# A change to a kernel

A Trainium2 kernel in raw Bass. Each change is traced through the code before it is run; then its result is given, and at the end why.

## The inputs

From the reference program:

~~~python
kernel_name = 'mk_vit_tower_d1_tok_img512_r4_c966cf'
~~~

The reference program's inputs, by name, type and shape:

~~~text
x: float32 [64, 3, 224, 224]
L0_tok_W: float32 [128, 2352]
L0_tok_b: float32 [128]
L0_tok_class_token: float32 [1, 128]
L0_tok_pos_embed: float32 [65, 128]
L0_attn_Wq: float32 [128, 128]
L0_attn_bq: float32 [128]
L0_attn_Wk: float32 [128, 128]
L0_attn_bk: float32 [128]
L0_attn_Wv: float32 [128, 128]
L0_attn_bv: float32 [128]
L0_attn_Wo: float32 [128, 128]
L0_attn_bo: float32 [128]
L0_ffn_ln_scale: float32 [128]
L0_ffn_ln_bias: float32 [128]
L0_ffn_shared_in_w: float32 [512, 128]
L0_ffn_shared_out_w: float32 [128, 256]
L0_ffn_shared_out_b: float32 [128]
L0_ffn_expert_in_w: float32 [512, 128]
L0_ffn_expert_out_weight: float32 [8, 128, 256]
L0_ffn_expert_out_bias: float32 [8, 128]
L0_ffn_group_gate_w: float32 [2, 128]
L0_ffn_expert_gate_w: float32 [8, 128]
L0_ffn_group_bias: float32 [2]
L0_ffn_expert_bias: float32 [8]
~~~

## The kernel

This version passes the check below. Parts that the changes do not touch are left out, as marked.

~~~python
from contextlib import ExitStack
import numpy as np
import concourse.bass as bass
from concourse import mybir
F32 = mybir.dt.float32
F32R = mybir.dt.float32r
ALU = mybir.AluOpType
ACT = mybir.ActivationFunctionType
AX = mybir.AxisListType
IMAGES, CHANNELS, SIDE, GRID = 64, 3, 224, 8
PATCH = SIDE // GRID
NPATCH = GRID * GRID
SEQ = NPATCH + 1
D = 128
IN_D = CHANNELS * PATCH * PATCH
NMAIN = IN_D // 128
NTAIL = IN_D - NMAIN * 128
GROUP_IMAGES = 8
GROUPS = IMAGES // GROUP_IMAGES
TOK = GROUP_IMAGES * NPATCH
TILES = TOK // 128
HEADS, DH = 8, 16
HP = HEADS // 2
H = 256
HC = H // 128
EXPERTS, EG = 8, 4
# ... lines 27 to 32 stand in the diff
NCONST = 312
def shape_constants():
# ... lines 35 to 38 left out
    i, j = np.meshgrid(np.arange(EG), np.arange(EG), indexing="ij")
    c[:, C_TRI:C_TRI + 16] = (j < i).reshape(1, 16)
    c[:, C_THR:C_THR + EG] = np.arange(EG)[None] - 1
# ... lines 42 to 49 left out
        self.sem = ctx.enter_context(nc.semaphore(name))
        self.per = per
def need(engine, event, g, k=None):
    value = event.per * g + (event.per if k is None else k)
    if isinstance(value, int) and value <= 0:
        return
    engine.wait_ge(event.sem, value)
def vit_tower(nc, A, out):
    ctx = ExitStack()
    with ctx:
# ... lines 60 to 63 left out
        def ev(name, per=1):
            return Event(ctx, nc, name, per)
        const = sb("const", [128, NCONST])
        w_patch = sb("w_patch", [128, NMAIN, D])
        w_patch_tail = sb("w_patch_tail", [NTAIL, D])
        tok_b = sb("tok_b", [128, 1])
        pos_t = sb("pos_t", [128, NPATCH])
        wq = sb("wq", [128, D])
        wk = sb("wk", [128, D])
        wv = sb("wv", [128, D])
        wo = sb("wo", [128, D])
        bk_col = sb("bk_col", [128, 1])
        bv_col = sb("bv_col", [128, 1])
        bq_row = sb("bq_row", [128, D])
        ln_scale = sb("ln_scale", [128, 1])
        ln_bias = sb("ln_bias", [128, 1])
        w_in_lo = sb("w_in_lo", [128, 2, 2 * H], F32R)
        w_in_hi = sb("w_in_hi", [128, 2, 2 * H], F32R)
        w_gate = sb("w_gate", [128, NGATE])
        gate_b = sb("gate_b", [128, NGATE])
        w_sout = sb("w_sout", [128, HC, D])
        w_eout_lo = sb("w_eout_lo", [128, HC, EXPERTS, D], F32R)
        w_eout_hi = sb("w_eout_hi", [128, HC, EXPERTS, D], F32R)
        out_bias = sb("out_bias", [EXPERTS + 1, D])
# ... lines 88 to 120 left out
        h2 = [sb(f"h2_{i}", [128, TOK]) for i in range(2)]
# ... lines 122 to 145 left out
        count_t = sb("count_t", [EXPERTS + 1, TOK])
        silu = [sb(f"silu{i}", [128, TOK]) for i in range(2)]
        hidden = sb("hidden", [128, HC, TOK])
        hidden_hi = sb("hidden_hi", [128, HC, TOK], F32R)
        hidden_lo = sb("hidden_lo", [128, HC, TOK], F32R)
        prod = [sb(f"prod{i}", [128, 2, EG * D]) for i in range(2)]
# ... lines 152 to 155 left out
        (bk_row, bo_row, cls_row, pos0_row, h_cls, hn_cls, hn_cls_t, q_cls_raw, q_cls, k_cls_raw, k_cls, qn_cls, v_cls,
         cc_mul) = free[:14]
        w_in_raw, w_eout_raw = silu, prod
# ... lines 159 to 187 left out
        B0 = ps("B0", [128, 512])
        B1 = ps("B1", [128, 512])
# ... lines 190 to 196 stand in the diff
        acc_full, hT_done = ev("acc_full"), ev("hT_done")
        nat_full, nat_done = ev("nat_full"), ev("nat_done")
        bn1_done, mv1_step = ev("bn1_done", TILES), ev("mv1_step", 6)
        var1_done, rstd1_done = ev("var1_done"), ev("rstd1_done")
        hn_done, hnt_full, hnt_done = ev("hn_done", TILES), ev("hnt_full"), ev("hnt_done")
# ... lines 202 to 209 left out
        pt_full, pt_done, pv_full = ev("pt_full", TILES), ev("pt_done", TILES), ev("pv_full", TILES)
        pcls_done, acls_done = ev("pcls_done", 2), ev("acls_done", 4)
        o1_done, attn_done = ev("o1_done", 4), ev("attn_done", 8)
        ot_full, ot_done, y_full = ev("ot_full"), ev("ot_done"), ev("y_full")
        hbo_done, h2_done = ev("hbo_done"), ev("h2_done")
        bn2_done, mv2_step = ev("bn2_done", TILES), ev("mv2_step", 6)
        var2_done, rstd2_done = ev("var2_done"), ev("rstd2_done")
        z_done, zt_full, zt_done = ev("z_done", TILES), ev("zt_full"), ev("zt_done", 2)
        zlo_done = ev("zlo_done")
        hhi_done, hlo_done = ev("hhi_done", HC), ev("hlo_done", HC)
        whi_done, wlo_done = ev("whi_done", 0), ev("wlo_done", 0)
# ... lines 221 to 229 left out
        pool_init = ev("pool_init", 0)
        hcls_step, cpow_step = ev("hcls_step", 0), ev("cpow_step", 0)
# ... lines 232 to 256 stand in the diff
            with engine.Fori(2, GROUPS - 3, 2) as g:
                body(g, 0)
# ... lines 259 to 261 left out
        def has_next(g):
            return not (isinstance(g, int) and g == GROUPS - 1)
        def has_last(g):
            return not (isinstance(g, int) and g == 0)
# ... lines 266 to 274 left out
        def _(sp):
            def load_x(g):
                for i, (a, b) in enumerate(PIECES):
                    need(sp, x_used, g - 1, i + 1)
                    src = A["x_main"][bass.ds(g, 1), :, a:b, :].rearrange("g p j t -> (g p) j t")
                    sp.dma_start(x_main[:, a:b, :], src).then_inc(x_in[i].sem, 16)
                need(sp, acc_full, g - 1)
                src = A["x_tail"][bass.ds(g, 1), :, :].rearrange("g p t -> (g p) t")
                sp.dma_start(x_tail[:, :], src).then_inc(x_in[-1].sem, 16)
            def store(g):
                need(sp, yout_done, g)
# ... lines 286 to 301 stand in the diff
            sp.dma_start(out[:, 0, :], y_out[0:IMAGES, 0:D]).then_inc(stored.sem, 16)
            sp.wait_ge(stored.sem, 32 * GROUPS + 16)
        @block.tensor
        def _(pe):
            mm = nc.tensor.matmul
            def transposes(dst, tiles, rows=128):
                for t, src in enumerate(tiles):
                    last = nc.tensor.transpose(dst[0:rows, t * 128:(t + 1) * 128], src, ident)
                return last
            def patch(g, j0, j1):
                if j0 == 0:
                    need(pe, hT_done, g - 1)
                for j in range(j0, j1):
# ... lines 315 to 320 stand in the diff
                            last.then_inc(x_used.sem, 1)
                    else:
                        need(pe, x_in[-1], g)
                        mm(acc[:, :], w_patch_tail[:, :], x_tail[:, :], start=False, stop=True)\
# ... lines 325 to 340 stand in the diff
            def k_sums(g):
                need(pe, kt_done, g)
# ... lines 343 to 346 left out
            def v_proj(g):
                need(pe, qraw_done, g)
                for t in range(TILES):
                    last = mm(B0[:, t * D:(t + 1) * D], hn_t[:, t * 128:(t + 1) * 128], wv[:, :], start=True, stop=True)
# ... lines 351 to 355 left out
            def score(g, p):
                if p == 0:
                    need(pe, q_done, g)
                    if has_last(g):
# ... lines 360 to 367 left out
            def prob_transpose(g, p):
                need(pe, exp_done, g, 2 * p + 2)
                dst = prob_bank(p)
                if p == 0:
                    need(pe, v_done, g)
                elif p == 1:
                    need(pe, q_done, g)
                else:
                    need(pe, pt_done, g, (1, 3)[p - 2])
                transposes(dst, [probs[p % 2][:, hp, :] for hp in range(HP)]).then_inc(pt_full.sem, 1)
            def prob_v(g, p):
                need(pe, pt_done, g, p + 1)
# ... lines 380 to 382 left out
                elif p == 2:
# ... lines 384 to 389 left out
            def attn_transpose(g):
                need(pe, attn_done, g)
                need(pe, pt_done, g, 2)
                if has_last(g):
                    need(pe, cnt_done, g - 1)
                transposes(B1, [attn_nat[:, t].rearrange("p h e d -> p (h e d)") for t in range(TILES)])\
                    .then_inc(ot_full.sem, 1)
# ... lines 397 to 408 stand in the diff
                need(pe, prod_done, g - 1)
                for t in range(tiles):
                    last = mm(C0[0:rows, t * NGATE:(t + 1) * NGATE], z_t[:, t * 128:t * 128 + rows], w_gate[:, :],
                              start=True, stop=True)
                last.then_inc(g_full.sem, 1)
            def ffn_in(g, k, n):
# ... lines 415 to 419 left out
                elif k == 1 and isinstance(g, int) and g == GROUPS:
                    need(pe, hid_done, g - 1)
                elif k == 1:
# ... lines 423 to 426 left out
                for bank, first, full in ((a_bank, c * 128, ina_full), (b_bank, H + c * 128, inb_full)):
                    cols = slice(first, first + 128)
                    mm(bank[:, 0:n], w_in_hi[:, net, cols], z_hi[:, 0:n], start=True, stop=False)
                    mm(bank[:, 0:n], w_in_hi[:, net, cols], z_lo[:, 0:n], start=False, stop=False)
                    mm(bank[:, 0:n], w_in_lo[:, net, cols], z_hi[:, 0:n], start=False, stop=True)\
                        .then_inc(full.sem, 1)
            def counts(g, tiles, rows):
                need(pe, count_done, g)
                if isinstance(g, int) and g >= GROUPS - 1:
                    need(pe, zt_done, g)
                else:
                    need(pe, pt_done, g + 1, 2)
                for t in range(tiles):
                    last = nc.tensor.transpose(B1[0:EXPERTS + 1, t * 128:t * 128 + rows], count[0:rows, t, :],
                                               ident[0:rows, 0:rows])
                last.then_inc(cnt_full.sem, 1)
            def shared_out(g, t, rows, final):
# ... lines 444 to 447 left out
                dst = C0[0:rows, t * D:(t + 1) * D]
                for c in range(HC):
                    mm(dst, hidden[:, c, cols], w_sout[:, c, :], start=(c == 0), stop=False)
                last = mm(dst, count_t[:, cols], out_bias[:, :], start=False, stop=True)
                if final:
                    last.then_inc(sh_full.sem, 1)
            def expert(g, u, rows):
                t, half = u // 2, u % 2
                if u == 1:
                    need(pe, ysh_done, g)
                elif u >= 2:
                    need(pe, prod_done, g, u - 1)
                if u == 0:
                    need(pe, hlo_done, g)
                dst = (C1, C0)[half]
                cols = slice(t * 128, t * 128 + rows)
                for c in range(HC):
                    w_hi, w_lo = (w[:, c, half * EG:(half + 1) * EG, :].rearrange("p e d -> p (e d)")
                                  for w in (w_eout_hi, w_eout_lo))
                    h_hi, h_lo = hidden_hi[:, c, cols], hidden_lo[:, c, cols]
                    mm(dst[0:rows, :], h_hi, w_hi, start=(c == 0), stop=False)
# ... lines 469 to 495 stand in the diff
                    gates(g - 1, TILES, 128)
                k_sums(g)
                v_proj(g)
                if last:
                    if isinstance(g, int) and g == 1:
                        pe.wait_ge(wlo_done.sem, 4)
# ... lines 502 to 506 left out
                    ffn_in(g - 1, 3, TOK)
                fill(0, 1)
# ... lines 509 to 560 stand in the diff
            L = GROUPS - 1
            gates(L, TILES, 128)
            need(pe, cscore_done, L)
# ... lines 564 to 567 left out
            ffn_in(L, 0, TOK)
            ffn_in(L, 1, TOK)
            ffn_in(L, 2, TOK)
            ffn_in(L, 3, TOK)
# ... lines 572 to 576 left out
            counts(L, TILES, 128)
            for t in range(TILES):
                shared_out(L, t, 128, t == TILES - 1)
            for u in range(6):
                expert(L, u, 128)
# ... lines 582 to 585 left out
            for pair in range(IMAGES // 2):
                last = mm(O[:, 2 * pair:2 * pair + 2], tc_pv[:, pair, :], const[:, C_B2:C_B2 + 2],
                          start=False, stop=(pair == IMAGES // 2 - 1), skip_group_check=True)
            last.then_inc(tpe.sem, 1)
            expert(L, 6, 128)
            pe.wait_ge(tact.sem, 4)
            mm(B0[0:IMAGES, 0:D], tc_attn_t[:, :], wo[:, :], start=True, stop=True).then_inc(tpe.sem, 1)
            expert(L, 7, 128)
# ... lines 594 to 601 left out
            expert(GROUPS, 0, IMAGES)
            expert(GROUPS, 1, IMAGES)
        @block.scalar
        def _(act):
            def go(dst, src, func=ACT.Copy, **kw):
                return nc.scalar.activation(dst, src, func, **kw)
            def natural(g, par):
                need(act, nat_full, g)
                need(act, h2_done, g - 2)
                go(h_nat[par][:, :], B0[:, :]).then_inc(nat_done.sem, 1)
            def normed_t(g):
                need(act, hnt_full, g)
                go(hn_t[:, :], B1[:, :]).then_inc(hnt_done.sem, 1)
            def k_plain(g):
                need(act, k_full, g)
                go(k_t[:, :], B1[:, :], ACT.Relu, bias=bk_col[:, 0:1]).then_inc(kt_done.sem, 1)
            def q_masked(g):
                need(act, qt_full, g)
                for e in range(2):
                    go(q_mask[:, :, e, :], B1[:, :].rearrange("p (b n) -> p b n", n=NPATCH),
                       scale=const[:, C_PAR + e:C_PAR + e + 1]).then_inc(q_done.sem, 1)
# ... lines 623 to 628 left out
            def k_blocks(g):
                need(act, k_full, g)
                for hp in range(HP):
                    r = slice(32 * hp, 32 * hp + 32)
                    go(k_bd[r, :, hp, 0:NPATCH], B1[r, :].rearrange("p (b m) -> p b m", m=NPATCH), ACT.Relu,
                       bias=bk_col[r, 0:1])\
                        .then_inc(kbd_done.sem, 1)
            def exps(g, p):
# ... lines 637 to 640 left out
                go(probs[p % 2][:, :, :].rearrange("p h (b m) -> p h b m", b=2),
                   shift[p % 2][:, :, :, 0:NPATCH].rearrange("p b h m -> p h b m"), ACT.Exp).then_inc(exp_done.sem, 1)
                go(exp_cls[:, p], shift[p % 2][:, :, :, NPATCH].rearrange("p b h -> p h b"), ACT.Exp)\
                    .then_inc(exp_done.sem, 1)
            def probs_out(g, p):
                need(act, pt_full, g, p + 1)
                if p >= 2:
                    need(act, pv_full, g, p - 1)
                go(probs_t[p % 2][:, :], prob_bank(p)[:, :]).then_inc(pt_done.sem, 1)
            def attn_out(g):
                need(act, ot_full, g)
                go(attn_t[:, :], B1[:, :]).then_inc(ot_done.sem, 1)
            def z_out(g, n):
                need(act, zt_full, g)
                need(act, inb_full, g - 1)
                for dst in (z_hi, z_t):
                    go(dst[:, 0:n], B1[:, 0:n], ACT.Identity, scale=ln_scale[:, 0:1], bias=ln_bias[:, 0:1])\
                        .then_inc(zt_done.sem, 1)
            def hidden_high(g, c, n):
                need(act, hid_done, g, HC + c + 1)
                go(hidden_hi[:, c, 0:n], silu[c][:, 0:n]).then_inc(hhi_done.sem, 1)
            def route_exp(g, tiles, rows):
                need(act, shift_done, g)
                go(e_exp[0:rows, 0:2 * tiles, :], e_shift[0:rows, 0:2 * tiles, :], ACT.Exp).then_inc(rexp_done.sem, 1)
            def silus(g, k, n):
# ... lines 666 to 669 left out
                    need(act, hlo_done, g - 1, k + 1)
                go(silu[k % 2][:, 0:n], ffn_banks(k)[0][:, 0:n], ACT.Silu).then_inc(silu_done.sem, 1)
# ... lines 672 to 684 stand in the diff
            act.wait_ge(pool_init.sem, POOL_INIT)
            act.wait_ge(cact.sem, 3)
            for hp in range(HP):
# ... lines 688 to 693 stand in the diff
                k_plain(g)
                k_blocks(g)
# ... lines 696 to 702 left out
                    silus(g - 1, 3, TOK)
                exps(g, 0)
# ... lines 705 to 721 stand in the diff
                probs_out(g, 2)
                if last:
                    counts_out(g - 1, TOK)
                probs_out(g, 3)
# ... lines 726 to 734 stand in the diff
            act.wait_ge(tdve.sem, 4)
            go(tc_exp[:, :, :], tc_shift[:, :, :], ACT.Exp).then_inc(tact.sem, 1)
            go(tc_cc_exp[:, :], tc_cc[:, :], ACT.Exp).then_inc(tact.sem, 1)
            for k in range(4):
                silus(L, k, TOK)
            act.wait_ge(tpe.sem, 2)
            go(tc_prob_t[:, :], B0[:, 0:256]).then_inc(tact.sem, 1)
            hidden_high(L, 0, TOK)
            hidden_high(L, 1, TOK)
            counts_out(L, TOK)
            act.wait_ge(tpe.sem, 3)
            go(tc_attn_t[:, :], O[:, 0:IMAGES]).then_inc(tact.sem, 1)
# ... lines 747 to 750 left out
            hidden_high(GROUPS, 0, IMAGES)
            hidden_high(GROUPS, 1, IMAGES)
            counts_out(GROUPS, IMAGES)
        @block.vector
        def _(dve):
            v = nc.vector
            def bcast(ap, n):
                return ap.unsqueeze(len(ap.shape)).to_broadcast(list(ap.shape) + [n])
            def moments(src, stats, m, var, scale, offset, bn_done, step, var_done, g, tiles, rows):
                r, T = slice(0, rows), slice(0, tiles)
                for t in range(tiles):
                    v.bn_stats(stats[r, t, :], src[r, t * 128:(t + 1) * 128]).then_inc(bn_done.sem, 1)
                need(dve, bn_done, g, tiles)
                v.tensor_tensor(m[r, 1, T], stats[r, T, 1], stats[r, T, 4], ALU.add).then_inc(step.sem, 1)
                v.tensor_tensor(m[r, 2, T], stats[r, T, 1], stats[r, T, 4], ALU.subtract).then_inc(step.sem, 1)
# ... lines 766 to 774 left out
            def normalise(dst, src, mv, rstd, done, tiles, rows):
                for t in range(tiles):
                    v.tensor_scalar(dst[0:rows, t * 128:(t + 1) * 128], src[0:rows, t * 128:(t + 1) * 128],
                                    mv[0:rows, 0, t:t + 1], rstd[0:rows, t:t + 1], ALU.subtract, ALU.mult)\
                        .then_inc(done.sem, 1)
            def tokens(g):
                need(dve, acc_full, g)
                v.scalar_tensor_tensor(h_t[:, :].rearrange("p (b n) -> p b n", n=NPATCH),
                                       acc[:, :].rearrange("p (b n) -> p b n", n=NPATCH), tok_b[:, 0:1],
                                       pos_t[:, :].unsqueeze(1).to_broadcast([128, GROUP_IMAGES, NPATCH]),
                                       ALU.add, ALU.mult).then_inc(hT_done.sem, 1)
# ... lines 786 to 842 left out
            def attn_sum(g, half):
# ... lines 844 to 848 left out
                dst = attn_nat[:, 2 * half:2 * half + 2].rearrange("p a h e d -> p (a h) e d")
# ... lines 850 to 854 left out
            def residual(g, par):
                need(dve, y_full, g)
                need(dve, hbo_done, g)
                v.tensor_tensor(h2[par][:, :], B0[:, :], h_nat[par][:, :], ALU.add).then_inc(h2_done.sem, 1)
            def norm2(g, src, tiles, rows):
                need(dve, h2_done, g)
                moments(src, stats2, mv2, var2, 1.0 + LN_EPS, LN_EPS * LN_EPS, bn2_done, mv2_step, var2_done, g, tiles,
                        rows)
                need(dve, rstd2_done, g)
                normalise(z_nat, src, mv2, rstd2, z_done, tiles, rows)
            def logits(g, tiles, rows):
# ... lines 866 to 870 left out
                v.tensor_tensor(e_logit[r, 0:S].rearrange("p (t a) e -> p t (a e)", a=2), gates_ps[:, :, 2:NGATE],
                                gb[:, :, 2:NGATE], ALU.add).then_inc(route_step.sem, 1)
# ... lines 873 to 901 left out
            def weights(g, tiles, rows):
# ... lines 903 to 912 left out
                chained(v.tensor_tensor(e_keep[r, 0:T], ex, count[r, 0:T, 0:EXPERTS], ALU.mult))
                chained(v.tensor_tensor(e_group[r, 0:T].rearrange("p t (a e) -> p t a e", e=EG),
                                        e_exp[r, 0:S].rearrange("p (t a) e -> p t a e", a=2), bcast(g_sel[r, 0:T], EG),
# ... lines 916 to 921 left out
                v.tensor_tensor(comb[r, 0:T], e_keep[r, 0:T], bcast(e_den[r, 3, 0:T], EXPERTS), ALU.mult)\
                    .then_inc(comb_done.sem, 1)
                assert n == route_step.per, n
            def hidden_mul(g, k, n):
# ... lines 926 to 928 left out
                dst = silu[c] if net else hidden[:, c]
                v.tensor_tensor(dst[:, 0:n], silu[k % 2][:, 0:n], ffn_banks(k)[1][:, 0:n], ALU.mult)\
                    .then_inc(hid_done.sem, 1)
            def shared_add(g, src, tiles, rows):
                need(dve, sh_full, g)
                need(dve, stored, g - 1)
                v.tensor_tensor(y_out[0:rows, 0:tiles * D], C0[0:rows, 0:tiles * D], src[0:rows, 0:tiles * D], ALU.add)\
                    .then_inc(ysh_done.sem, 1)
            def weigh(g, u, rows):
                t, half = u // 2, u % 2
                need(dve, e_full, g, u + 1)
                if u == 0:
                    need(dve, comb_done, g)
                if half == 0:
                    if t >= 2:
                        need(dve, tree_done, g, t - 1)
                    else:
                        need(dve, tree_done, g - 1, t + 3)
                src = (C1, C0)[half]
                v.tensor_tensor(prod[t % 2][0:rows, half, :].rearrange("p (e d) -> p e d", d=D),
                                src[0:rows, :].rearrange("p (e d) -> p e d", d=D),
                                bcast(comb[0:rows, t, half * EG:(half + 1) * EG], D), ALU.mult).then_inc(prod_done.sem, 1)
            def output(g, tiles, rows):
                need(dve, ysh_done, g)
                need(dve, tree_done, g, tiles)
# ... lines 954 to 960 stand in the diff
            v.bn_stats(cls_stats[:, :], h_cls[:, :]).then_inc(hcls_step.sem, 1)
            dve.wait_ge(hcls_step.sem, 2)
            v.bn_aggr(cls_mv[:, :], cls_stats[:, :]).then_inc(hcls_step.sem, 1)
            dve.wait_ge(cpow_step.sem, 2)
            dve.wait_ge(hcls_step.sem, 3)
            v.tensor_scalar(hn_cls[:, :], h_cls[:, :], cls_mv[:, 0:1], cls_rstd[:, 0:1], ALU.subtract, ALU.mult)\
                .then_inc(hcls_step.sem, 1)
            tokens(0)
            dve.wait_ge(cpe.sem, 2)
            v.tensor_tensor(q_cls_raw[:, :], O[:, 0:128], bq_row[:, :], ALU.add).then_inc(cdve.sem, 1)
            v.tensor_tensor(k_cls_raw[:, :], O[:, 128:256], bk_row[:, :], ALU.add).then_inc(cdve.sem, 1)
            dve.wait_ge(cdve.sem, 3)
            v.tensor_scalar(q_cls[:, :], q_cls_raw[:, :], 0.0, None, ALU.max).then_inc(cdve.sem, 1)
# ... lines 974 to 986 left out
            v.tensor_tensor(bo2[:, :], O[:, 384:512], bo_row[:, :], ALU.add).then_inc(cdve.sem, 1)
# ... lines 988 to 993 left out
            v.tensor_tensor(v_cls_rows[:, :], v_cls[:, :], const[:, C_HMASK:C_HMASK + 128], ALU.mult)\
# ... lines 995 to 1000 left out
            v.tensor_tensor(cc_pick[:, :], cc_row[:, :], const[:, C_HROW:C_HROW + 8], ALU.mult).then_inc(cdve.sem, 1)
            dve.wait_ge(cdve.sem, 18)
            dve.wait_ge(cact.sem, 3)
            v.tensor_scalar(k_sel[:, HEADS:16], const[:, C_HEAD:C_HEAD + HEADS], qn_cls_t[:, 0:1], None, ALU.mult)\
                .then_inc(cdve.sem, 1)
            v.tensor_reduce(cc_col[:, :], cc_pick[:, :], AX.X, ALU.add).then_inc(cdve.sem, 1)
            norm1(0, 0)
            def body(g, par):
                nxt, last = has_next(g), has_last(g)
                q_add(g)
# ... lines 1011 to 1016 stand in the diff
                    hidden_mul(g - 1, 2, TOK)
# ... lines 1018 to 1029 left out
                row_sums(g, 2)
                attn_sum(g, 0)
# ... lines 1032 to 1058 stand in the diff
            dve.wait_ge(tpe.sem, 1)
            s = O[:, 0:256].rearrange("p (a m) -> p a m", m=NPATCH)
# ... lines 1061 to 1064 left out
            v.tensor_tensor(tc_shift[:, :, :], s, bcast(tc_max[:, :], NPATCH), ALU.subtract).then_inc(tdve.sem, 1)
            v.tensor_scalar(tc_cc[:, :], tc_max[:, :], -1.0, cc_col[:, 0:1], ALU.mult, ALU.add).then_inc(tdve.sem, 1)
            hidden_mul(L, 0, TOK)
# ... lines 1068 to 1076 left out
            for half in range(2):
                v.tensor_tensor(tc_pcc_bd[:, half],
                                tc_pcc[:, 2 * half:2 * half + 2].unsqueeze(1).to_broadcast([128, 16, 2]),
                                bcast(const[:, C_PMASK:C_PMASK + 16], 2), ALU.mult).then_inc(tdve.sem, 1)
            v.tensor_tensor(tc_prob[:, :, :], tc_exp[:, :, :], bcast(tc_sum[:, 2, :], NPATCH), ALU.mult)\
                .then_inc(tdve.sem, 1)
            hidden_mul(L, 1, TOK)
            hidden_mul(L, 2, TOK)
            hidden_mul(L, 3, TOK)
# ... lines 1086 to 1090 left out
            shared_add(L, h2[1], TILES, 128)
            weigh(L, 0, 128)
            weigh(L, 1, 128)
# ... lines 1094 to 1098 left out
            for u in range(2, 7):
                weigh(L, u, 128)
            dve.wait_ge(tpe.sem, 4)
            v.tensor_tensor(h2[0][0:IMAGES, 0:D], B0[0:IMAGES, 0:D], h_cls_bo[0:IMAGES, :], ALU.add)\
                .then_inc(h2_done.sem, 1)
            norm2(GROUPS, h2[0], 1, IMAGES)
            weigh(L, 7, 128)
            output(L, TILES, 128)
# ... lines 1107 to 1111 left out
            shared_add(GROUPS, h2[0], 1, IMAGES)
            weigh(GROUPS, 0, IMAGES)
            weigh(GROUPS, 1, IMAGES)
            output(GROUPS, 1, IMAGES)
        @block.gpsimd
        def _(pool):
            q = nc.gpsimd
            def norm_scale1(g):
                need(pool, var1_done, g)
                q.tensor_tensor(rstd1[:, :], var1[:, :], neg_half[:, :], ALU.pow).then_inc(rstd1_done.sem, 1)
# ... lines 1122 to 1125 left out
            def bias_residual(g, par):
                need(pool, nat_done, g)
                need(pool, hn_done, g)
                q.tensor_tensor(h_nat[par][:, :].rearrange("p (t d) -> p t d", d=D),
                                h_nat[par][:, :].rearrange("p (t d) -> p t d", d=D),
                                bo2[:, :].unsqueeze(1).to_broadcast([128, TILES, D]), ALU.add).then_inc(hbo_done.sem, 1)
            def class_value(g, half):
# ... lines 1133 to 1138 left out
                for a in range(2):
                    q.tensor_tensor(attn_cls[half][:, a],
# ... lines 1141 to 1146 stand in the diff
                q.tensor_tensor(z_lo[:, 0:n], z_t[:, 0:n], z_hi[:, 0:n].bitcast(F32), ALU.subtract)\
                    .then_inc(zlo_done.sem, 1)
            def hidden_low(g, c, n):
                need(pool, hhi_done, g, c + 1)
                q.tensor_tensor(hidden_lo[:, c, 0:n], silu[c][:, 0:n],
                                hidden_hi[:, c, 0:n].bitcast(F32), ALU.subtract).then_inc(hlo_done.sem, 1)
            def expert_sum(g, t, rows):
                need(pool, prod_done, g, 2 * t + 2)
                r, p = slice(0, rows), prod[t % 2]
                q.tensor_tensor(p[r, 0, :], p[r, 0, :], p[r, 1, :], ALU.add).then_inc(tree1_done.sem, 1)
                need(pool, tree1_done, g, t + 1)
                q.tensor_tensor(p[r, 0, 0:2 * D], p[r, 0, 0:2 * D], p[r, 0, 2 * D:4 * D], ALU.add)\
                    .then_inc(tree2_done.sem, 1)
                need(pool, tree2_done, g, t + 1)
                if t == 0:
                    need(pool, yout_done, g - 1)
                q.tensor_tensor(routed[r, t, :], p[r, 0, 0:D], p[r, 0, D:2 * D], ALU.add)\
                    .then_inc(tree_done.sem, 1)
# ... lines 1165 to 1173 left out
            norm_scale1(0)
            pool.wait_ge(cdve.sem, 16)
            def body(g, par):
                nxt, last = has_next(g), has_last(g)
                if last:
                    z_low(g - 1, TOK)
                bias_residual(g, par)
# ... lines 1181 to 1209 stand in the diff
            pool.wait_ge(tact.sem, 3)
            q.tensor_tensor(tc_pv[64:128, :, :].rearrange("p a (h e d) -> p (a h) e d", e=2, d=DH),
                            v_bd[64:128, :, :, 1, :].rearrange("p a h (e d) -> p (a h) e d", e=2),
                            tc_prob_t[64:128, :].rearrange("p (a e) -> p a e", e=2).unsqueeze(3)
                            .to_broadcast([64, 128, 2, DH]), ALU.mult).then_inc(tpool.sem, 1)
            pool.wait_ge(tpool.sem, 1)
            hidden_low(L, 0, TOK)
            hidden_low(L, 1, TOK)
            expert_sum(L, 0, 128)
            expert_sum(L, 1, 128)
            expert_sum(L, 2, 128)
            norm_scale2(GROUPS, 1, IMAGES)
            expert_sum(L, 3, 128)
# ... lines 1223 to 1225 left out
            expert_sum(GROUPS, 0, IMAGES)
OUT_SHAPE = (IMAGES, SEQ, D)
def kernel(x, L0_tok_W, L0_tok_b, L0_tok_class_token, L0_tok_pos_embed, L0_attn_Wq, L0_attn_bq, L0_attn_Wk,
# ... lines 1229 to 1237 left out
    main = NMAIN * 128
# ... lines 1239 to 1245 left out
    layouts = {
        "x_main": xg[:, :main].reshape(GROUPS, NMAIN, 128, TOK).transpose(0, 2, 1, 3),
        "x_tail": xg[:, main:],
        "w_patch": wp[:main].reshape(NMAIN, 128, D).transpose(1, 0, 2),
        "w_patch_tail": wp[main:],
        "tok_b": col(L0_tok_b), "pos_t": pos[1:].T, "pos0_row": pos[0:1], "cls_row": L0_tok_class_token,
        "wq": t(L0_attn_Wq), "wk": t(L0_attn_Wk), "wv": t(L0_attn_Wv), "wo": t(L0_attn_Wo),
# ... lines 1253 to 1265 left out
    arrays, A = {}, {}
    for name, a in layouts.items():
        a = np.ascontiguousarray(a)
        arrays[f"in_{name}"] = a
        A[name] = nc.dram_tensor(f"in_{name}", a.shape, mybir.dt.from_np(a.dtype), kind="ExternalInput").ap()
# ... lines 1271 to 1274 left out
~~~

## The check

Each version is built for the chip and then run in the instruction-level simulator with its race detector on. The run must end, and the outputs must be finite and agree with the reference within bounds. A version can fail by a data race, a semaphore race, a deadlock, NaN or inf, wrong values, a read of memory that it has not written, or a refusal by the build. The simulator fills memory that was never written with NaN and refuses most reads of bytes that still belong to an earlier tile. The race detector takes semaphore waits and drains, with what follows from them, as order. Queue order serves between TensorE's matmuls and transposes, except in the row-tile case below; on another engine it does not order a compute instruction's write after an earlier compute instruction's read, whatever the distance. It also counts as data races, when nothing orders them, two engines on one PSUM bank and 32-partition quadrant, reads included; two matmuls from different row tiles of one tiling mode into one bank and quadrant; and two Pool instructions in which different Q7 cores both read or both write the same 16 partitions, the cores being counted from each operand's start partition. A wait on an engine's compute instruction covers its earlier compute instructions. Most reads of SBUF or PSUM bytes last written under another tensor's name are refused, padding included.

## Change 1, to the kernel above

~~~diff
--- before.py
+++ after.py
@@ -27,6 +27,7 @@
 NGATE = 2 + EXPERTS
 ATTN_EPS = 1e-6
 LN_EPS = 1e-5
+AHEAD = 6
 PIECES = [(j, j + 3) for j in range(0, NMAIN, 3)]
 C_ID, C_PAR, C_TRI, C_THR, C_HROW, C_HMASK, C_PMASK = 0, 128, 130, 146, 150, 158, 286
 C_B2, C_HEAD = 302, 304
@@ -190,7 +191,8 @@
         O = ps("O", [128, 512])
         C0 = ps("C0", [128, 512])
         C1 = ps("C1", [128, 512])
-        w_first, w_rest = ev("w_first", 0), ev("w_rest", 0)
+        w_piece = [ev(f"w_piece{i}", 0) for i in range(len(PIECES))]
+        w_first, w_row, w_ffn = ev("w_first", 0), ev("w_row", 0), ev("w_ffn", 0)
         x_in = [ev(f"x_in{i}", 16) for i in range(len(PIECES) + 1)]
         x_used = ev("x_used", len(PIECES))
         stored = ev("stored", 32)
@@ -232,25 +234,23 @@
         cpe, cact, cdve = ev("cpe", 0), ev("cact", 0), ev("cdve", 0)
         tpe, tact, tdve, tpool = ev("tpe", 0), ev("tact", 0), ev("tdve", 0), ev("tpool", 0)
         POOL_INIT = 4
-        first_loads = [(w_patch[:, :, :], A["w_patch"]), (w_patch_tail[:, :], A["w_patch_tail"]),
-                       (tok_b[:, :], A["tok_b"]), (pos_t[:, :], A["pos_t"]), (const[:, :], A["const"])]
-        rest_loads = [(wq[:, :], A["wq"]), (wk[:, :], A["wk"]), (wv[:, :], A["wv"]), (wo[:, :], A["wo"]),
-                      (bk_col[:, :], A["bk_col"]), (bv_col[:, :], A["bv_col"]),
-                      (bq_row[:, :], A["bq_row"].to_broadcast([128, D])),
-                      (bk_row[:, :], A["bk_row"].to_broadcast([128, D])),
-                      (bo_row[:, :], A["bo_row"].to_broadcast([128, D])),
-                      (cls_row[:, :], A["cls_row"].to_broadcast([128, D])),
-                      (pos0_row[:, :], A["pos0_row"].to_broadcast([128, D])),
-                      (ln_scale[:, :], A["ln_scale"]), (ln_bias[:, :], A["ln_bias"]),
-                      (w_in_raw[0][:, :], A["w_in"][:, 0]), (w_in_raw[1][:, :], A["w_in"][:, 1]),
-                       (w_gate[:, 0:2], A["w_gate_g"]), (w_gate[:, 2:NGATE], A["w_gate_e"]),
-                      (gate_b[:, 0:2], A["gate_b_g"].to_broadcast([128, 2])),
-                      (gate_b[:, 2:NGATE], A["gate_b_e"].to_broadcast([128, EXPERTS])),
-                      (w_sout[:, :, :], A["w_sout"]),
-                      (w_eout_raw[0][:, :, :], A["w_eout"][:, 0].rearrange("p (a e) d -> p a (e d)", e=EG)),
-                      (w_eout_raw[1][:, :, :], A["w_eout"][:, 1].rearrange("p (a e) d -> p a (e d)", e=EG)),
-                      (out_bias[0:EXPERTS, :], A["expert_bias"]), (out_bias[EXPERTS:EXPERTS + 1, :], A["shared_bias"])]
-        FIRST, REST = 16 * len(first_loads), 16 * len(rest_loads)
+        first_loads = [(w_patch_tail[:, :], A["w_patch_tail"]), (tok_b[:, :], A["tok_b"]), (pos_t[:, :], A["pos_t"]),
+                       (const[:, :], A["const"])]
+        row_loads = [(cls_row, A["cls_row"].to_broadcast([128, D])), (pos0_row, A["pos0_row"].to_broadcast([128, D])),
+                     (wq[:, :], A["wq"]), (wk[:, :], A["wk"]), (wv[:, :], A["wv"]), (wo[:, :], A["wo"]),
+                     (bq_row[:, :], A["bq_row"].to_broadcast([128, D])), (bk_row, A["bk_row"].to_broadcast([128, D])),
+                     (bo_row, A["bo_row"].to_broadcast([128, D])),
+                     (bk_col[:, :], A["bk_col"]), (bv_col[:, :], A["bv_col"]),
+                     (ln_scale[:, :], A["ln_scale"]), (ln_bias[:, :], A["ln_bias"])]
+        ffn_loads = [(w_in_raw[0][:, :], A["w_in"][:, 0]), (w_in_raw[1][:, :], A["w_in"][:, 1]),
+                     (w_eout_raw[0][:, :, :], A["w_eout"][:, 0].rearrange("p (a e) d -> p a (e d)", e=EG)),
+                     (w_eout_raw[1][:, :, :], A["w_eout"][:, 1].rearrange("p (a e) d -> p a (e d)", e=EG)),
+                     (w_gate[:, 0:2], A["w_gate_g"]), (w_gate[:, 2:NGATE], A["w_gate_e"]),
+                     (gate_b[:, 0:2], A["gate_b_g"].to_broadcast([128, 2])),
+                     (gate_b[:, 2:NGATE], A["gate_b_e"].to_broadcast([128, EXPERTS])),
+                     (w_sout[:, :, :], A["w_sout"]),
+                     (out_bias[0:EXPERTS, :], A["expert_bias"]), (out_bias[EXPERTS:EXPERTS + 1, :], A["shared_bias"])]
+        FIRST, ROW, FFN = 16 * len(first_loads), 16 * len(row_loads), 16 * len(ffn_loads)
         def groups(engine, body):
             body(0, 0)
             body(1, 1)
@@ -286,16 +286,15 @@
                 for b2 in range(2):
                     sp.dma_start(out_rows(g, b2), y_out[64 * b2:64 * b2 + 64, :].rearrange("n (t d) -> n t d", d=D))\
                         .then_inc(stored.sem, 16)
-            for dst, src in first_loads[:1]:
-                sp.dma_start(dst, src).then_inc(w_first.sem, 16)
             load_x(0)
-            for dst, src in rest_loads[14:]:
-                sp.dma_start(dst, src).then_inc(w_rest.sem, 16)
             def body(g, par):
                 if has_next(g):
                     load_x(g + 1)
                 if has_last(g):
                     store(g - 1)
+                else:
+                    for dst, src in ffn_loads:
+                        sp.dma_start(dst, src).then_inc(w_ffn.sem, 16)
             groups(sp, body)
             store(GROUPS - 1)
             need(sp, yout_done, GROUPS)
@@ -315,6 +314,8 @@
                     for i, (a, _) in enumerate(PIECES):
                         if j == a:
                             need(pe, x_in[i], g)
+                            if isinstance(g, int) and g == 0:
+                                pe.wait_ge(w_piece[i].sem, 16)
                     if j < NMAIN:
                         last = mm(acc[:, :], w_patch[:, j, :], x_main[:, j, :], start=(j == 0), stop=False)
                         if any(j == b - 1 for _, b in PIECES):
@@ -325,16 +326,18 @@
                             .then_inc(acc_full.sem, 1)
             def to_natural(g):
                 need(pe, hT_done, g)
-                need(pe, h2_done, g - 1)
+                need(pe, pt_done, g - 1)
                 transposes(B0, [h_t[:, t * 128:(t + 1) * 128] for t in range(TILES)]).then_inc(nat_full.sem, 1)
             def normed_t(g):
                 need(pe, hn_done, g)
-                need(pe, zt_done, g - 1)
+                need(pe, ot_done, g - 1)
                 transposes(B1, [hn_nat[:, t * 128:(t + 1) * 128] for t in range(TILES)]).then_inc(hnt_full.sem, 1)
             def k_proj(g):
                 need(pe, hnt_done, g)
+                need(pe, zt_done, g - 1)
                 mm(B1[:, :], wk[:, :], hn_t[:, :], start=True, stop=True).then_inc(k_full.sem, 1)
             def q_proj(g):
+                need(pe, h2_done, g - 1)
                 for t in range(TILES):
                     last = mm(B0[:, t * D:(t + 1) * D], hn_t[:, t * 128:(t + 1) * 128], wq[:, :], start=True, stop=True)
                 last.then_inc(q_full.sem, 1)
@@ -397,12 +400,16 @@
             def out_proj(g):
                 need(pe, ot_done, g)
                 need(pe, pt_done, g)
+                if has_next(g):
+                    need(pe, nat_done, g + 1)
                 for t in range(TILES):
                     last = mm(B0[:, t * D:(t + 1) * D], attn_t[:, t * 128:(t + 1) * 128], wo[:, :],
                               start=True, stop=True)
                 last.then_inc(y_full.sem, 1)
             def z_transpose(g):
                 need(pe, z_done, g)
+                if has_next(g):
+                    need(pe, hnt_done, g + 1)
                 transposes(B1, [z_nat[:, t * 128:(t + 1) * 128] for t in range(TILES)]).then_inc(zt_full.sem, 1)
             def gates(g, tiles, rows):
                 need(pe, zt_done, g)
@@ -469,27 +476,32 @@
                     mm(dst[0:rows, :], h_hi, w_lo, start=False, stop=False)
                     last = mm(dst[0:rows, :], h_lo, w_hi, start=False, stop=(c == HC - 1))
                 last.then_inc(e_full.sem, 1)
+            patch(0, 0, 9)
             pe.wait_ge(w_first.sem, FIRST)
-            patch(0, 0, NMAIN + 1)
-            pe.wait_ge(w_rest.sem, REST)
+            pe.wait_ge(w_row.sem, ROW)
             pe.wait_ge(hcls_step.sem, 4)
             nc.tensor.transpose(B1[:, 0:128], hn_cls[:, :], ident).then_inc(cpe.sem, 1)
+            patch(0, 9, 11)
             pe.wait_ge(cact.sem, 1)
             mm(O[:, 0:128], hn_cls_t[:, :], wq[:, :], start=True, stop=True)
             mm(O[:, 128:256], hn_cls_t[:, :], wk[:, :], start=True, stop=True)
             mm(O[:, 256:384], hn_cls_t[:, :], wv[:, :], start=True, stop=True)
             mm(O[:, 384:512], bv_col[:, 0:1].to_broadcast([128, 128]), wo[:, :], start=True, stop=True)\
                 .then_inc(cpe.sem, 1)
-            to_natural(0)
+            patch(0, 11, 15)
             pe.wait_ge(cdve.sem, 9)
             nc.tensor.transpose(C0[:, 0:128], k_cls[:, :], ident)
             nc.tensor.transpose(C0[:, 128:256], qn_cls[:, :], ident).then_inc(cpe.sem, 1)
+            patch(0, 15, NMAIN + 1)
+            to_natural(0)
+            patch(1, 0, AHEAD)
             normed_t(0)
             def body(g, par):
                 nxt, last = has_next(g), has_last(g)
+                ahead = 0 if last else AHEAD
                 def fill(j0, j1):
-                    if nxt:
-                        patch(g + 1, j0, j1)
+                    if nxt and j1 > ahead:
+                        patch(g + 1, max(j0, ahead), j1)
                 k_proj(g)
                 q_proj(g)
                 if last:
@@ -509,52 +521,50 @@
                 score(g, 0)
                 fill(1, 3)
                 score(g, 1)
-                fill(3, 4)
+                fill(3, 5)
                 prob_transpose(g, 0)
-                fill(4, 5)
+                fill(5, 6)
                 prob_v(g, 0)
                 score(g, 2)
-                fill(5, 7)
+                fill(6, 9)
                 prob_transpose(g, 1)
-                fill(7, 8)
+                fill(9, 10)
                 prob_v(g, 1)
                 score(g, 3)
-                fill(8, 10)
+                fill(10, 13)
                 prob_transpose(g, 2)
                 if last:
                     counts(g - 1, TILES, 128)
-                fill(10, 11)
+                fill(13, 14)
                 prob_v(g, 2)
-                fill(11, 12)
+                fill(14, 17)
                 prob_transpose(g, 3)
                 if last:
                     shared_out(g - 1, 0, 128, False)
                     shared_out(g - 1, 1, 128, False)
                 prob_v(g, 3)
+                fill(17, NMAIN + 1)
                 if last:
                     shared_out(g - 1, 2, 128, False)
                     shared_out(g - 1, 3, 128, True)
                     expert(g - 1, 0, 128)
-                    expert(g - 1, 1, 128)
-                fill(12, 14)
                 attn_transpose(g)
-                if last:
-                    expert(g - 1, 2, 128)
-                out_proj(g)
-                fill(14, NMAIN + 1)
-                if last:
-                    expert(g - 1, 3, 128)
                 if nxt:
                     to_natural(g + 1)
                 if last:
+                    expert(g - 1, 1, 128)
+                out_proj(g)
+                if last:
+                    expert(g - 1, 2, 128)
+                if nxt:
+                    normed_t(g + 1)
+                if last:
+                    expert(g - 1, 3, 128)
                     expert(g - 1, 4, 128)
                 z_transpose(g)
                 if last:
                     expert(g - 1, 5, 128)
                     expert(g - 1, 6, 128)
-                if nxt:
-                    normed_t(g + 1)
-                if last:
                     expert(g - 1, 7, 128)
             pe.wait_ge(cdve.sem, 19)
             groups(pe, body)
@@ -672,13 +682,16 @@
             def counts_out(g, n):
                 need(act, cnt_full, g)
                 go(count_t[:, 0:n], B1[0:EXPERTS + 1, 0:n]).then_inc(cnt_done.sem, 1)
-            for dst, src in first_loads[1:]:
-                act.dma_start(dst, src).then_inc(w_first.sem, 16)
-            for dst, src in rest_loads[:14]:
-                act.dma_start(dst, src).then_inc(w_rest.sem, 16)
+            for i, (a, b) in enumerate(PIECES):
+                act.dma_start(w_patch[:, a:b, :], A["w_patch"][:, a:b, :]).then_inc(w_piece[i].sem, 16)
+                if i == 0:
+                    for dst, src in first_loads:
+                        act.dma_start(dst, src).then_inc(w_first.sem, 16)
+                elif i == 1:
+                    for dst, src in row_loads:
+                        act.dma_start(dst, src).then_inc(w_row.sem, 16)
             act.wait_ge(cpe.sem, 1)
             go(hn_cls_t[:, :], B1[:, 0:128]).then_inc(cact.sem, 1)
-            natural(0, 0)
             act.wait_ge(cpe.sem, 3)
             go(k_cls_t[:, :], C0[:, 0:1]).then_inc(cact.sem, 1)
             go(qn_cls_t[:, :], C0[:, 128:129]).then_inc(cact.sem, 1)
@@ -688,6 +701,7 @@
                 r = slice(32 * hp, 32 * hp + 32)
                 go(k_bd[r, :, hp, NPATCH:SEQ], k_cls_t[r, 0:1].unsqueeze(2).to_broadcast([32, GROUP_IMAGES, 1]))\
                     .then_inc(cact.sem, 1)
+            natural(0, 0)
             normed_t(0)
             def body(g, par):
                 nxt, last = has_next(g), has_last(g)
@@ -705,17 +719,14 @@
                 if last:
                     hidden_high(g - 1, 0, TOK)
                 exps(g, 1)
-                if last:
+                probs_out(g, 0)
+                if last:
+                    hidden_high(g - 1, 1, TOK)
                     route_exp(g - 1, TILES, 128)
-                    hidden_high(g - 1, 1, TOK)
                 else:
-                    act.wait_ge(w_rest.sem, REST)
+                    act.wait_ge(w_ffn.sem, FFN)
                     for i in range(2):
                         go(w_in_hi[:, i], w_in_raw[i][:, :]).then_inc(whi_done.sem, 1)
-                    for c in range(HC):
-                        go(w_eout_hi[:, c].rearrange("p e d -> p (e d)"), w_eout_raw[c].rearrange("p a b -> p (a b)"))\
-                            .then_inc(whi_done.sem, 1)
-                probs_out(g, 0)
                 exps(g, 2)
                 probs_out(g, 1)
                 exps(g, 3)
@@ -726,9 +737,12 @@
                 attn_out(g)
                 if nxt:
                     natural(g + 1, 1 - par)
+                    normed_t(g + 1)
                 z_out(g, TOK)
-                if nxt:
-                    normed_t(g + 1)
+                if not last:
+                    for c in range(HC):
+                        go(w_eout_hi[:, c].rearrange("p e d -> p (e d)"), w_eout_raw[c].rearrange("p a b -> p (a b)"))\
+                            .then_inc(whi_done.sem, 1)
             groups(act, body)
             L = GROUPS - 1
             route_exp(L, TILES, 128)
@@ -954,7 +968,7 @@
                 v.tensor_tensor(y_out[0:rows, 0:tiles * D], y_out[0:rows, 0:tiles * D],
                                 routed[0:rows, 0:tiles].rearrange("p t d -> p (t d)"), ALU.add).then_inc(yout_done.sem, 1)
             dve.wait_ge(w_first.sem, FIRST)
-            dve.wait_ge(w_rest.sem, REST)
+            dve.wait_ge(w_row.sem, ROW)
             v.tensor_tensor(h_cls[:, :], cls_row[:, :], pos0_row[:, :], ALU.mult).then_inc(hcls_step.sem, 1)
             v.tensor_copy(k_sel[:, 0:HEADS], const[:, C_HEAD:C_HEAD + HEADS]).then_inc(cdve.sem, 1)
             dve.wait_ge(hcls_step.sem, 1)
@@ -1011,6 +1025,8 @@
                 if last:
                     logits(g - 1, TILES, 128)
                 q_norm(g)
+                if last and has_last(g - 1):
+                    output(g - 2, TILES, 128)
                 if last:
                     hidden_mul(g - 1, 0, TOK)
                     hidden_mul(g - 1, 1, TOK)
@@ -1032,27 +1048,25 @@
                 row_sums(g, 3)
                 attn_scale(g, 1)
                 attn_sum(g, 1)
+                if nxt:
+                    tokens(g + 1)
                 if last:
                     shared_add(g - 1, h2[1 - par], TILES, 128)
                     weigh(g - 1, 0, 128)
-                    weigh(g - 1, 1, 128)
-                    weigh(g - 1, 2, 128)
-                residual(g, par)
-                norm2(g, h2[par], TILES, 128)
-                if nxt:
-                    tokens(g + 1)
-                if last:
-                    weigh(g - 1, 3, 128)
-                    weigh(g - 1, 4, 128)
                 if nxt:
                     norm1(g + 1, 1 - par)
                 if last:
-                    weigh(g - 1, 5, 128)
-                    weigh(g - 1, 6, 128)
-                    weigh(g - 1, 7, 128)
-                    output(g - 1, TILES, 128)
+                    weigh(g - 1, 1, 128)
+                residual(g, par)
+                if last:
+                    weigh(g - 1, 2, 128)
+                norm2(g, h2[par], TILES, 128)
+                if last:
+                    for u in range(3, 2 * TILES):
+                        weigh(g - 1, u, 128)
             groups(dve, body)
             L = GROUPS - 1
+            output(L - 1, TILES, 128)
             logits(L, TILES, 128)
             choose(L, TILES, 128)
             weights(L, TILES, 128)
@@ -1141,6 +1155,17 @@
                                     p_cls[half][:, a].unsqueeze(3).to_broadcast([128, HP, 2, DH]),
                                     v_cls_hp[:, :, :].unsqueeze(2).to_broadcast([128, HP, 2, DH]), ALU.mult)\
                         .then_inc(acls_done.sem, 1)
+            def weights_low():
+                for i in range(2):
+                    pool.wait_ge(whi_done.sem, i + 1)
+                    q.tensor_tensor(w_in_lo[:, i], w_in_raw[i][:, :], w_in_hi[:, i].bitcast(F32), ALU.subtract)\
+                        .then_inc(wlo_done.sem, 1)
+                for c in range(HC):
+                    pool.wait_ge(whi_done.sem, 3 + c)
+                    q.tensor_tensor(w_eout_lo[:, c].rearrange("p e d -> p (e d)"),
+                                    w_eout_raw[c].rearrange("p a b -> p (a b)"),
+                                    w_eout_hi[:, c].rearrange("p e d -> p (e d)").bitcast(F32), ALU.subtract)\
+                        .then_inc(wlo_done.sem, 1)
             def z_low(g, n):
                 need(pool, zt_done, g)
                 need(pool, inb_full, g - 1)
@@ -1181,29 +1206,18 @@
                 if last:
                     hidden_low(g - 1, 0, TOK)
                     hidden_low(g - 1, 1, TOK)
-                else:
-                    for i in range(2):
-                        pool.wait_ge(whi_done.sem, i + 1)
-                        q.tensor_tensor(w_in_lo[:, i], w_in_raw[i][:, :], w_in_hi[:, i].bitcast(F32), ALU.subtract)\
-                            .then_inc(wlo_done.sem, 1)
-                    for c in range(HC):
-                        pool.wait_ge(whi_done.sem, 3 + c)
-                        q.tensor_tensor(w_eout_lo[:, c].rearrange("p e d -> p (e d)"),
-                                        w_eout_raw[c].rearrange("p a b -> p (a b)"),
-                                        w_eout_hi[:, c].rearrange("p e d -> p (e d)").bitcast(F32), ALU.subtract)\
-                            .then_inc(wlo_done.sem, 1)
                 class_value(g, 0)
                 class_value(g, 1)
+                if nxt:
+                    norm_scale1(g + 1)
                 if last:
                     expert_sum(g - 1, 0, 128)
                 norm_scale2(g, TILES, 128)
                 if last:
-                    expert_sum(g - 1, 1, 128)
-                if nxt:
-                    norm_scale1(g + 1)
-                if last:
-                    expert_sum(g - 1, 2, 128)
-                    expert_sum(g - 1, 3, 128)
+                    for t in range(1, TILES):
+                        expert_sum(g - 1, t, 128)
+                else:
+                    weights_low()
             groups(pool, body)
             L = GROUPS - 1
             z_low(L, TOK)
~~~

### Trace

1. Hunks in order.
 - AHEAD = 6.
 - Semaphores: w_rest goes; w_piece[i], w_row and w_ffn come.
 - Load lists regrouped into first (4), row (13) and ffn (11). FIRST = 64, ROW = 208, FFN = 176.
 - SP: x loads first; ffn_loads inside body 0 after load_x(1).
 - patch: waits w_piece[i] >= 16 for g = 0.
 - to_natural, normed_t, k_proj, q_proj, out_proj, z_transpose: new waits over B0 and B1.
 - PE prologue: patch(0) cut into 0-9, 9-11, 11-15, 15-19; to_natural(0) moved after them; patch(1, 0, 6) added.
 - PE body: fills re-spaced, next-group transposes moved up.
 - ACT: w_patch in pieces; natural(0) moved behind the cact work; hidden_high, route_exp, probs_out(0), weight roundings and normed_t moved.
 - DVE: w_row wait; output deferred a group; tokens and norm1 before residual.
 - Pool: weights_low at the end of body 0; norm_scale1 earlier.

2. Load counts. first_loads has w_patch_tail, tok_b, pos_t, const: 4 x 16 = 64. row_loads: cls_row, pos0_row, wq, wk, wv, wo, bq_row, bk_row, bo_row, bk_col, bv_col, ln_scale, ln_bias = 13, so 208. ffn_loads: two w_in, two w_eout, two w_gate, two gate_b, w_sout, two out_bias = 11, so 176. Every wait takes a full total, and the Trainium skill's page "DMA: Bandwidth & Descriptors" says that only the full increment shows all data landed. Each w_piece semaphore carries one transfer and is waited at 16. These waits are sound.

3. patch pieces. IN_D = 3 * 28 * 28 = 2352, NMAIN = 18, NTAIL = 48. PIECES = (0,3), (3,6), ..., (15,18), six of them. The prologue cuts 9, 11, 15, 19 cover j = 0..18 once. Does a cut inside a piece miss a wait? At 11, piece (9,12) was already waited for at j = 9 on the same PE stream, so j = 11 is covered. The tail j = 18 needs w_patch_tail, and `pe.wait_ge(w_first.sem, FIRST)` precedes it. `ident` is in const, also under w_first, before the first transpose.

4. PE prologue, run by hand, with the DVE stream beside it.
 PE:
 a. patch(0, 0, 9): needs x_in[0..2] and w_piece[0..2]; all come from SP and ACT queues without conditions. Runs.
 b. waits w_first 64, w_row 208, hcls_step 4; transposes hn_cls, cpe = 1.
 c. patch(0, 9, 11).
 d. waits cact 1; projections into O; cpe = 2.
 e. patch(0, 11, 15).
 f. `pe.wait_ge(cdve.sem, 9)`.
 g. k_cls and qn_cls transposes, cpe = 3.
 h. patch(0, 15, NMAIN + 1), whose j = 18 matmul carries acc_full.
 DVE:
 a. waits w_first, w_row; h_cls, hcls_step 1; k_sel copy, cdve = 1; bn_stats 2; bn_aggr 3; waits cpow_step 2; hn_cls, hcls_step 4.
 b. `tokens(0)`, which starts with `need(dve, acc_full, g)`.
 c. `dve.wait_ge(cpe.sem, 2)`, then q_cls_raw and k_cls_raw, cdve = 3, and onward to 9.

5. Question: can DVE pass tokens(0) while PE stands at f? need computes per * 0 + 1 = 1, an int above 0, so the wait is emitted as acc_full >= 1. The only increment of acc_full is on the `w_patch_tail` matmul with stop=True, in the branch for j = NMAIN = 18. Before f the PE has issued j = 0..14 only, so acc_full is 0.

6. Question: can cdve reach 9 without passing tokens(0)? Before it, only the k_sel copy increments cdve, giving 1. The next printed wait, `dve.wait_ge(cdve.sem, 3)`, follows the two raw adds, which agrees with 1 + 2 = 3 and leaves no room for another engine's increments up to there. Both adds stand after tokens(0). Does the diff move tokens(0)? Hunk 954 to 968 and hunk 1011 to 1025 both have offset 14, and tokens(0) lies between them unchanged. So DVE waits for acc_full from h, and h stands behind f, which waits for DVE's cdve. The old order issued the whole of patch(0) before any of these waits; that order is what the change removed. The cycle has no timing in it.

7. Does another engine free it? ACT prologue: DMAs, cpe 1, hn_cls_t (cact = 1), then waits cpe 3, which comes at g. Pool waits cdve 16 before its body. SP stalls in load_x(1) as well: piece index 4, (12,15), can be released by j = 14, but (15,18) needs x_used 6, and x_tail needs acc_full 1. None increments cdve or acc_full.

8. Does something else fail earlier? Up to f, PE touches acc, B1 and O. B1 is read by ACT after cpe 1. DVE does not reach its reads of O. w_patch pieces are written to disjoint column ranges and read after their own waits; x_main pieces likewise. Rewriting x_main (0..11) for group 1 waits for x_used i + 1, counted on PE matmuls. `cls_row`, `pos0_row`, `bk_row` and `bo_row` now go to dma_start without `[:, :]`; the definition of `free` is left out, so whether they are views is not visible and no refusal can be claimed.

9. Remaining places, briefly. B0 in the body: to_natural(g+1) waits pt_done(g), out_proj waits nat_done(g+1), q_proj(g+1) waits h2_done(g). B1: ot_done(g), hnt_done(g+1), zt_done(g) chain through normed_t, z_transpose, k_proj. Body 0's chain norm1(1), nat_done(1), out_proj(0), residual(0), z_done(0) has no cycle: norm_scale1(1) precedes norm_scale2(0) on Pool, and tokens(1) precedes both on DVE. weights_low reads silu and prod at the end of body 0, and PE waits `wlo_done` 4 at g = 1 before any ffn_in. h_t is rewritten by tokens(g+1) after acc_full(g+1), later on PE than to_natural(g). No second fault follows from printed lines.

10. Weighing: the prologue cycle of PE (cdve >= 9 before patch(0, 15, 19)) and DVE (acc_full >= 1 before cdve passes 1) is met on every schedule, before PE, DVE, ACT or Pool reaches its group body. The unseen form of `free` is the only possible earlier failure. The run is expected to stop with PE, DVE, ACT, Pool and SP all waiting.

Verdict before the run: it deadlocks (chance of passing: 3 in 100).

### Result

The version deadlocked.

~~~text
DeadlockException: Deadlock detected!
simulate(): machine quiescent with 24 timeline(s) still parked — deadlock:
  core 0 I-2288: parked on SemWait { wait: SyncWait { sync_type: semaphore, id: 196, ant_name: Some("cpe"), wait_mode: sem_ge_imm, wait_value: Some(3), wait_reg: None }, receive_overhead_ns: 8 }
  core 0 I-2890: parked on SemWait { wait: SyncWait { sync_type: semaphore, id: 118, ant_name: Some("acc_full"), wait_mode: sem_ge_imm, wait_value: Some(1), wait_reg: None }, receive_overhead_ns: 7 }
[cut]
~~~

## Trying a fix

Steps 4 to 6 found it: I-2890, parked on acc_full >= 1, matches `tokens(0)`; I-2288, parked on cpe >= 3, matches the ACT wait of step 7. PE's cdve >= 9 precedes the last patch pieces. The message is cut before any cdve line. Finishing patch(0) before that wait breaks the cycle.

~~~diff
--- before.py
+++ after.py
@@ -489,9 +489,8 @@
             mm(O[:, 384:512], bv_col[:, 0:1].to_broadcast([128, 128]), wo[:, :], start=True, stop=True)\
                 .then_inc(cpe.sem, 1)
-            patch(0, 11, 15)
+            patch(0, 11, NMAIN + 1)
             pe.wait_ge(cdve.sem, 9)
             nc.tensor.transpose(C0[:, 0:128], k_cls[:, :], ident)
             nc.tensor.transpose(C0[:, 128:256], qn_cls[:, :], ident).then_inc(cpe.sem, 1)
-            patch(0, 15, NMAIN + 1)
             to_natural(0)
             patch(1, 0, AHEAD)
~~~

The acc_full matmul now precedes the cdve wait and needs only loads issued without that wait, so `tokens(0)` can finish and cdve can reach 9. The cuts 9, 11, 19 still cover all pieces once, and no semaphore count changes. The remaining risk is a fault in the reordered group bodies that the deadlock hid. The printed waits over B0, B1, y_out and the loads appear closed, but left-out lines limit that reading. Chance of passing: 80 in 100.

The patched version passed the check.

The pass confirms that finishing patch(0) before the `cdve` wait breaks the cycle, and that the reordered bodies hold no second fault the check sees; the patched version was not run on a chip. It cures the fault. Given up is the issue of j = 15 to 18 after the class transposes; the other cuts stand. Moving `tokens(0)` behind the `cdve` increments that PE waits for might break the cycle too; some of those increments stand in left-out lines.

## Why change 1 failed

The deciding rule comes from the code: each engine meets its waits in stream order, so a wait on one stream and a wait on another must not each stand before the increment that releases the other. In the passing kernel `patch(0, 0, NMAIN + 1)` was issued whole before any `cdve` wait, which protected the same `tokens(0)` line. A chip would hang too: an unsatisfiable set of semaphore waits is a hang cause in the Trainium skill's "Debugging Trainium Hangs".

The trace in hindsight. Steps 4 to 6 decided it.

Step 8 gives too narrow a range in "Rewriting x_main (0..11) for group 1": j = 0..14 has been issued at the stop, so five pieces are released and columns 0..14 may be rewritten, as step 7 itself implies. The order by `x_used` holds all the same.

Two doubts are settled. The bare `cls_row`, `bk_row` and similar destinations, which rested on the left-out `free` definition, build: the deadlock was already met in the simulator. The patched version's pass shows that the body order of step 9 neither deadlocks nor races in the check.

To carry over. When a block of work is split around waits on another engine, find which piece now posts the completion semaphore and check that the other engine does not wait for it, directly or through a third engine, before the increments that release the split.
